# A change to a kernel

A Trainium2 kernel in raw Bass. Each change is traced through the code before it is run; then its result is given, and at the end why.

## The inputs

The reference program's inputs, by name, type and shape:

~~~text
x: float32 [1250, 1024]
src: int32 [21250]
dst: int32 [21250]
edge_type_8: int32 [21250]
edge_weight: float32 [21250]
L0_gnn_wenc: float32 [500, 1024]
L0_gnn_benc: float32 [500]
L0_gnn_wdec: float32 [1024, 500]
L0_gnn_bdec: float32 [1024]
L0_gnn_conv_weight: float32 [500, 500]
L0_gnn_lin_weight: float32 [500, 500]
L0_ffn_w1: float32 [4, 1024, 512]
L0_ffn_b1: float32 [4, 512]
L0_ffn_w2: float32 [4, 512, 1024]
L0_ffn_b2: float32 [4, 1024]
L0_ffn_wr: float32 [1024, 4]
L0_ffn_br: float32 [4]
L1_gnn_weight: float32 [8, 1024, 1024]
L1_gnn_root: float32 [1024, 1024]
L1_gnn_bias: float32 [1024]
L1_gnn_w_gate: float32 [2048, 1024]
L1_gnn_b_gate: float32 [1024]
L1_ffn_gate_w: float32 [8, 1024]
L1_ffn_gate_b: float32 [8]
L1_ffn_expert_bias: float32 [8]
L1_ffn_w1: float32 [8, 1024, 512]
L1_ffn_b1: float32 [8, 512]
L1_ffn_w2: float32 [8, 512, 1024]
L1_ffn_b2: float32 [8, 1024]
~~~

## The kernel

This version passes the check below. Parts that the changes do not touch are left out, as marked.

~~~python
from contextlib import ExitStack
import concourse.bass as bass
import numpy as np
from concourse import mybir
F32 = mybir.dt.float32
F32R = mybir.dt.float32r
BF16 = mybir.dt.bfloat16
I32 = mybir.dt.int32
U32 = mybir.dt.uint32
ALU = mybir.AluOpType
ACT = mybir.ActivationFunctionType
AX = mybir.AxisListType
P = 128
N_NODES = 1250
D = 1024
NT = -(-N_NODES // P)
NPAD = NT * P
LAST = N_NODES - (NT - 1) * P
KD = D // P
# ... lines 20 to 31 left out
SLOTS = 2 * PAIRS
# ... lines 33 to 46 left out
UNIT_END = [slots_before(j, NT) + CHANGE for j in range(3)]
assert SLOTS % RING == 0 and slots_before(3, NT) + END == SLOTS
REL = 8
# ... lines 50 to 55 stand in the diff
TSLOTS = (N_NODES + E1 * (P - 1)) // P
TTURNS = (TSLOTS - 3) // 2
TCOLS = TSLOTS + 1
# ... lines 59 to 63 left out
TOKG = [(0, 512), (512, 512), (1024, 256)]
ESLOTS = (TOP0 * N_NODES + E0 * (P - 1)) // P
# ... lines 66 to 86 left out
T_LN4 = T_U + 2 * NT
T_SLOT = T_LN4
A_ENC = 0
# ... lines 90 to 96 stand in the diff
V_PRE0 = V_ROUTE + 1
V_LIST0 = V_PRE0 + 1
V_ROOT = V_LIST0 + 1
# ... lines 100 to 107 left out
HT = NT // 2
A_REL = A_Y + 2 * NT
# ... lines 110 to 124 left out
def build(nc, a, out):
    ctx = ExitStack()
    with ctx:
        def sb(name, shape, dt=F32):
# ... lines 129 to 152 left out
        def place(name, region, shape, dt=F32, skip=0):
            return nc.alloc_sbuf_tensor_at(name, shape, dt, offset=at[region] + 4 * skip)
        X = place("X", "x", [P, NT, D])
        XT = place("XT", "xt", [P, KD, NPAD])
# ... lines 157 to 159 left out
        rows_h2 = XT[:].rearrange("p k n -> p (k n)")[:, 0:RING0 * EMBP].rearrange("p (b n) -> p b n", n=EMBP)
        XN = place("XN", "xn", [P, 2, D])
# ... lines 162 to 164 left out
        pair0 = place("pair0", "xt", [P, NT, D])
        pair1 = place("pair1", "u", [P, NT, D])
        ln2_rows = place("ln2_rows", "u", [P, NT, D])
        exp_raw = [place(f"exp_raw{i}", r, [P, 8, HALF], skip=8 * HALF) for i, r in enumerate(("xt", "u"))]
        exp_tail = [place(f"exp_tail{h}", r, [P, KH, HALF], skip=16 * HALF) for h, r in enumerate(("xt", "u"))]
        exp_w = place("exp_w", "xt", [P, 3, 20, HALF], F32R)
        exp_x = place("exp_x", "os", [P, 3, 2, KH, P], F32R)
        exp_rows = [place(f"exp_rows{b}", "xn", [P, D], skip=b * D) for b in range(2)]
        exp_h = place("exp_h", "hot", [P, HID])
        exp_hT = [place(f"exp_hT{b}", r, [P, KH, P], skip=n) for b, (r, n) in enumerate((("hot", HID), ("lists", 0)))]
        exp_b1 = place("exp_b1", "lists", [P, ESLOTS, KH], skip=HID)
        exp_gb = place("exp_gb", "lists", [P, ESLOTS, KH], skip=HID + P)
        assert ESLOTS * KH <= P and HID + P + ESLOTS * KH <= 4 * SLOTS
        exp_mine = place("exp_mine", "hot", [P, ESLOTS, E0])
        exp_pick = place("exp_pick", "hot", [P, ESLOTS, KH, E0], skip=128)
        exp_hr = [place(f"exp_hr{b}", "xn", [P, KH, P], skip=D + b * HID) for b in range(2)]
        exp_hp = [place(f"exp_hp{b}", r, [P, 2, KH, P], F32R, skip=n) for b, (r, n) in enumerate((("xn", 0), ("os", D)))]
        exp_out = [place(f"exp_out{b}", r, [P, D]) for b, r in enumerate(("b2", "os"))]
        c_kept = place("c_kept", "xt", [P, D], skip=16 * HALF)
        b2_rows = place("b2_rows", "xt", [E0, D], skip=16 * HALF + D)
        wh = place("wh", "w", [P, 8, HALF], F32R)
# ... lines 186 to 195 left out
        c21 = [place(f"c21_{b}", r, [P, HALF], skip=n) for b, (r, n) in enumerate((("hot", 0), ("hot", HALF), ("lists", 0)))]
# ... lines 197 to 200 left out
        score_rows = place("score_rows", "os", [8, NPAD])
# ... lines 202 to 253 left out
        iota_free = sb("iota_free", [P, SLOTS])
        iota_part = sb("iota_part", [P, 1])
        ident = sb("ident", [P, P])
        before = sb("before", [P, P])
# ... lines 258 to 272 left out
        hot = XN[:, 0, :].rearrange("p (c n) -> p c n", n=P)
# ... lines 274 to 283 left out
        bg_up = sb("bg_up", [P, 2, E0 * KH])
        w_route = sb("w_route", [P, KD, E0])
        b_route = sb("b_route", [P, E0])
        w_route2 = sb("w_route2", [P, KD, E1])
        b_route2 = sb("b_route2", [P, 2, E1])
        logits = sb("logits", [P, NT, 8])
        top = sb("top", [P, NT, 8])
        top_at = sb("top_at", [P, NT, 8], U32)
        top_f = sb("top_f", [P, NT, 8])
        gsm = sb("gsm", [P, 6, NT])
        pair_lane_oh = place("pair_lane_oh", "xn", [P, PT, P], F32R)
# ... lines 295 to 302 left out
        pair_key, pair_pos, pair_lane, pair_slot, pair_far, pair_tmp, pair_id, pair_k = (
# ... lines 304 to 309 left out
        exp_list = sb("exp_list", [P, ESLOTS], I32)
# ... lines 311 to 354 left out
        a_bank, v_bank, t_bank = banks[0:2], banks[2:4], banks[4:6]
        sum_bank = [banks[2], banks[3], banks[6], banks[7]]
        list_bank = banks[6]
        x4_bank, route_bank, scores4 = banks[6:8], banks[0], banks[1]
# ... lines 359 to 388 left out
        stats_ready, std_ready, xn_ready = sem("stats_ready"), sem("std_ready"), sem("xn_ready")
        t_full, t_read = sem("t_full"), sem("t_read")
        a_full, a_read = sem("a_full"), sem("a_read")
        v_full, v_read = sem("v_full"), sem("v_read")
# ... lines 393 to 403 left out
        gelu_b_ready, exp_piece_free, exp_wl_ready, exp_put1_done = map(sem, ("gelu_b_ready", "exp_piece_free", "exp_wl_ready", "exp_put1_done"))
        gate_exp_in, gate_exp_ready = sem("gate_exp_in"), sem("gate_exp_ready")
        (exp_w_in,) = sems(E0, "exp_w_in")
        pair_perm_ready, exp_list_ready, exp_at_ready = map(sem, ("pair_perm_ready", "exp_list_ready", "exp_at_ready"))
        exp_x_full, exp_xT_ready, exp_up_full, exp_h_ready = map(sem, ("exp_x_full", "exp_xT_ready", "exp_up_full", "exp_h_ready"))
# ... lines 409 to 441 left out
        exp_hb_ready, exp_hh_ready, exp_hl_ready, exp_wh_ready, c_keep_ready = agg_zero, consts_ready, scatter_ready, gelu_b_ready, list_ready
        stage_out = [(exp_h_out, 16 * (ESLOTS - ESLOTS // 2)), (b2_in, 16)]
        quad_in = dict(zip((11, 21, 12, 22), exp_w_in))
        part_in = x_in[0]
        a21_moved, A21 = iota_done, 5
        unit_last_in, UNIT_LAST = bias_in, 16
# ... lines 448 to 455 stand in the diff
            return quad_in[q], 48 + 16 * r
        def u2_free(i, r, n):
            return u2_out[i][0], u2_out[i][1] + 16 * (2 * (r - 1) + n)
# ... lines 459 to 472 left out
        def exp_rows_here(s):
            return rows_in[s % 2], SUM_ROWS[s % 2] + 16 * (s // 2 + 1)
# ... lines 475 to 496 left out
        def _(sp):
# ... lines 498 to 500 left out
            for i in range(2):
                lo, hi = (0, 4) if i == 0 else (4, NT - 1)
                sp.dma_start(X[:, lo:hi, :], tiles[:, lo:hi, :]).then_inc(x_in[i], 16)
            sp.wait_ge(pad_zero, 1)
            sp.dma_start(X[0:LAST, NT - 1, :], a["x"][(NT - 1) * P:N_NODES, :]).then_inc(x_in[2], 16)
# ... lines 506 to 526 left out
            sp.wait_ge(a_full, A_H2)
# ... lines 528 to 548 left out
            for m in range(NT):
                sp.wait_ge(xn_ready, NT + m + 1)
                sp.dma_start(xn_dram[m * P:(m + 1) * P, :], ln2_rows[:, m, :]).then_inc(xn_stored, 16)
# ... lines 552 to 558 stand in the diff
            sp.wait_ge(exp_wl_ready, 8)
            first_weights(3, raw[:])
            second_weights(0, tails)
# ... lines 562 to 568 left out
            for s in range(2, ESLOTS):
# ... lines 570 to 578 left out
                if s == ONE_EXPERT + 3:
                    sp.wait_ge(c_part_ready, E0)
# ... lines 581 to 596 left out
            for m in range(NT):
                sp.wait_ge(x_tile_ready, 2 * NT + m + 1)
                sp.dma_start(x3_dram[m * P:(m + 1) * P, :], X[:, m, :]).then_inc(x3_stored, 16)
# ... lines 600 to 614 left out
            for i in range(HT):
                sp.wait_ge(sl_ready, SL_READY + i + 1)
                sp.dma_start(s_dram[:, :, i, :].rearrange("j p n -> p j n"), stage[i % 2][:].bitcast(F32).rearrange("p j k n -> p j (k n)")).then_inc(stage_out[i % 2][0], 16)
                if i == 2:
                    sp.wait_ge(a_full, A_REL)
# ... lines 620 to 626 left out
            for r in range(1, REL):
# ... lines 628 to 636 left out
                sp.wait_ge(a_full, full_at(r, M7) + HT)
                lower_left_from(s_dram[2:4], part_in)
                sp.wait_ge(wl_ready, pieces_at(r, M5) + 5)
                if more:
# ... lines 641 to 643 left out
                    sp.wait_ge(a_full, full_at(r, M3) + HT)
# ... lines 645 to 647 left out
            sp.wait_ge(a_full, full_at(REL - 1, M3) + HT)
            lower_left_from(a21_dram, a21_moved)
            bottom = [a["L1_gnn_w_gate"][D:2 * D, h * HALF:(h + 1) * HALF] for h in range(2)]
            top = [a["L1_gnn_w_gate"][0:D, h * HALF:(h + 1) * HALF] for h in range(2)]
            def next_unit(j, src):
# ... lines 653 to 656 left out
                sp.wait_ge(v_full, V_ROOT + j * NT)
# ... lines 658 to 661 left out
            for j in range(2):
                sp.wait_ge(v_full, V_ROOT + 3 * NT + 2 * j + 6)
                for h in range(2):
                    rows = slice(4 * j * P, 4 * (j + 1) * P)
                    sp.dma_start(gate_raw[h][:, 4 * j:4 * j + 4, :], wide(top[h][rows, :])).then_inc(parts_in[2 * h + j], 16)
            for k in range(2):
                sp.wait_ge(gate0_out[k], 16 * NT)
            def store_x4(m):
                sp.dma_start(x3_dram[m * P:(m + 1) * P, :], X[:, m, :]).then_inc(x4_stored, 16)
# ... lines 671 to 683 left out
            def weights(new, loads, arrived):
                sp.sem_inc(sp_turn, 1)
# ... lines 686 to 688 left out
                with sp.Else():
                    sp.sem_inc(arrived, 16 * len(loads))
            def slot_words(s):
                at = slice(s, s + 1) if isinstance(s, int) else bass.ds(s, 1)
                return (sp.value_load(slot_exp[0:1, at], min_val=0, max_val=E1 - 1),
                        sp.value_load(slot_new[0:1, at], min_val=0, max_val=1))
# ... lines 695 to 712 left out
            sp.wait_ge(slot_exp_ready, 1)
            e, new = slot_words(1)
            load_w1(e, new, 1)
# ... lines 716 to 735 stand in the diff
            pool.wait_ge(pad_zero, 1)
            pool.iota(iota_free[:], [[1, SLOTS]], base=0, channel_multiplier=0,
                      allow_small_or_imprecise_dtypes=True).then_inc(iota_done, 1)
# ... lines 739 to 745 left out
            pool.memset(ident[:], 0.0).then_inc(iota_done, 1)
            pool.wait_ge(iota_done, 4)
            pool.affine_select(out=ident[:], in_=ident[:], compare_op=ALU.not_equal, fill=1.0, base=0,
# ... lines 749 to 765 left out
            def gather_expert(s):
                pool.indirect_dma_start(exp_rows[s % 2][:], None, xn_dram, bass.IndirectOffsetOnAxis(ap=exp_list[:, s:s + 1], axis=0)
                                        ).then_inc(exp_rows_in[s % 2], 16)
            def put_expert(s):
                pool.wait_ge(exp_out_ready, 2 * s + 2)
                pool.indirect_dma_start(pair_rows, bass.IndirectOffsetOnAxis(ap=exp_put[:, s:s + 1], axis=0), exp_out[s % 2][:], None,
# ... lines 772 to 779 stand in the diff
            for s in range(ESLOTS):
                put_expert(s)
            pool.wait_ge(inv_stored, 16)
            pool.wait_ge(a_full, A_Y + 1)
            inv_rows = inv_dram.rearrange("n (r o) -> (n r) o", o=1)
            with pool.Fori(0, SLOTS // RING) as i:
                pool.tensor_copy(at_ring[:, 0, :], l_inv_at[:, bass.ds(RING * i, RING)]).then_inc(at_ready, 1)
                pool.wait_ge(at_ready, i + 1)
                pool.sem_inc(issued, 1)
# ... lines 789 to 793 left out
                pool.sem_inc(issued, 1)
                pool.tensor_copy(l_inv[:, bass.ds(RING * i, RING)], inv_ring[:, :]).then_inc(inv_kept, 1)
                pool.wait_ge(inv_kept, i + 1)
                pool.sem_inc(issued, 1)
            pool.sem_inc(inv_listed, 1)
            pool.wait_ge(bias_u_in, 16)
            pool.wait_ge(x3_stored, 16 * NT)
            pool.wait_ge(a_full, full_at(REL - 1, M5) + HT)
# ... lines 802 to 829 left out
            pool.sem_inc(tok_out_free, 2)
            for s in range(TSLOTS):
# ... lines 832 to 840 left out
                if s >= 2:
                    pool.wait_ge(out_done[s % 2], 16 * (s // 2))
                    pool.sem_inc(tok_out_free, 1)
# ... lines 844 to 848 left out
        def _(pe):
            mm = nc.tensor.matmul
            pe.sem_inc(slot_summed, RING0)
# ... lines 852 to 865 left out
            mm(v_bank[0][:, 16:16 + NT], ones[:], pre[:, 1, :], start=True, stop=True).then_inc(v_full, 1)
# ... lines 867 to 883 left out
            for g, (lo, n) in enumerate(TOKG):
                pe.wait_ge(t_read, T_LN1 + 2 * min(NT, (lo + n) // P))
                for c in range(KE):
                    q = A_ENC + g * KE + c
                    if q >= 2:
                        pe.wait_ge(a_read, q - 1)
                    for k in range(KD):
                        last = mm(a_bank[q % 2][:, 0:n], w[:, k, c * P:(c + 1) * P], XT[:, k, lo:lo + n],
                                  start=(k == 0), stop=(k == KD - 1))
                        if k == KD - 1:
                            last.then_inc(a_full, 1)
# ... lines 895 to 899 left out
            pe.wait_ge(a_read, last_enc)
            w = unit(UNIT_CONVLIN)
            def from_h(base, k0, tiles=range(NT), between=lambda: None):
                for m in tiles:
                    q = base + m
                    pe.wait_ge(a_read, q - 1)
                    for k in range(KE):
                        last = mm(a_bank[q % 2][:], hT[:, k, m * P:(m + 1) * P], w[:, k0 + k, :],
                                  start=(k == 0), stop=(k == KE - 1))
                        if k == KE - 1:
                            last.then_inc(a_full, 1)
# ... lines 911 to 913 left out
            for s in range(SLOTS):
# ... lines 915 to 921 left out
                mm(sum_bank[s % 4][:, 0:EMBC], hot[:, s % RING, :], rows_h2[:, s % RING0, 0:EMBC], start=True, stop=True).then_inc(slot_summed, 1)
            def transpose_agg(m):
                transpose4(T_AGG + m, [agg[:, m, c * P:(c + 1) * P] for c in range(KE)])
            def decode(m):
                pe.wait_ge(t_read, T_AGG + m + 1)
                for h in range(2):
                    q = V_DEC + 2 * m + h
                    pe.wait_ge(v_read, q - 1)
                    o = v_bank[q % 2]
# ... lines 931 to 936 left out
                    last.then_inc(v_full, 1)
            def transpose_x2(m):
                pe.wait_ge(xn_ready, NT + m + 1)
                for j in range(2):
                    if m >= 1:
                        pe.wait_ge(exp_xT_ready, 2 * m + j - 1)
# ... lines 943 to 980 stand in the diff
            exp_regs = [pe.alloc_register(f"pe_exp{k}") for k in range(2)]
            def place_of(at, s):
                pe.reg_load([exp_regs[s % 2]], at[0:1, s:s + 1])
                return pe.snap(exp_regs[s % 2], min_val=0, max_val=2)
            def expert_rows(n):
                s, j = divmod(n, 2)
                if j == 0:
                    pe.wait_ge(*exp_rows_here(s))
                if n >= 2:
                    pe.wait_ge(exp_xl_ready, n - 1)
                for c in range(4):
                    last = nc.tensor.transpose(tx_bank[j][:, c * P:(c + 1) * P], exp_rows[s % 2][:, (4 * j + c) * P:(4 * j + c + 1) * P], ident[:])
                last.then_inc(exp_x_full, 1)
# ... lines 994 to 1044 left out
            pe.wait_ge(exp_at_ready, 1)
            expert_rows(0)
            expert_rows(1)
# ... lines 1048 to 1056 stand in the diff
                at = place_of(exp_down_at, s)
                for h in range(2):
                    expert_down(s, h, at)
                    if s == 0 and h == 0:
                        expert_hidden(ESLOTS - 1)
                if s == CONST_AT:
# ... lines 1063 to 1065 left out
                    for h in range(2):
                        cols = slice(h * HALF, (h + 1) * HALF)
                        mm(csum_bank[h], ones[:], c_kept[:, cols], start=True, stop=False)
                        mm(csum_bank[h], ones[0:E0, :], b2_rows[:, cols], start=False, stop=True).then_inc(csum_ready, 1)
# ... lines 1070 to 1074 left out
            for m in range(NT):
# ... lines 1076 to 1080 left out
                else:
                    pe.wait_ge(a_read, A_Y + m - 1)
# ... lines 1083 to 1093 left out
                last.then_inc(a_full, 1)
# ... lines 1095 to 1115 left out
            def bank_free(r, n):
                if n < 3:
                    pe.wait_ge(sums_read, summed_at(r) - HT + n + 3)
                elif n == 6:
                    pe.wait_ge(a_read, copied_at(r))
                elif 8 <= n < 8 + HT:
                    pe.wait_ge(a_read, copied_at(r) + n - 7)
                elif n >= 8 + HT:
                    pe.wait_ge(sums_read, summed_at(r) + n - 7 - HT)
            with pe.Fori(1, REL) as r:
                for p in range(7):
# ... lines 1127 to 1130 left out
                    for i in range(HT):
# ... lines 1132 to 1142 left out
                        last.then_inc(a_full, 1)
# ... lines 1144 to 1159 left out
            for j in range(4):
                for m in range(NT):
# ... lines 1162 to 1170 left out
                    for k in range(KD):
# ... lines 1172 to 1176 left out
                        if k == KD - 1:
                            last.then_inc(v_full, 1)
# ... lines 1179 to 1203 left out
            def transpose_scores(m):
# ... lines 1205 to 1207 left out
                nc.tensor.transpose(scores4[:, m * 8:m * 8 + E1], score_ring[0:E1, m % 2, :], ident[0:E1, 0:E1]).then_inc(score_full, 1)
            pe.wait_ge(consts_in, 16 * 7)
            transpose_u(0)
            for m in range(NT):
# ... lines 1212 to 1216 left out
                for h in range(2):
# ... lines 1218 to 1226 left out
                    last.then_inc(v_full, 1)
# ... lines 1228 to 1240 left out
            mm(b[:, 16:16 + E1], ones[:], pre[:, 1, 0:E1], start=True, stop=True).then_inc(v_full, 1)
# ... lines 1242 to 1246 left out
            last.then_inc(v_full, 1)
# ... lines 1248 to 1293 left out
        def _(act):
# ... lines 1295 to 1369 left out
            in_raw = [raw[:, k, :] for k in range(KD)]
# ... lines 1371 to 1702 left out
            new, next_new = new_experts(0)
# ... lines 1704 to 1707 left out
            def act_slot(i, b):
                new, next_new = new_experts(2 * i + (2 - b))
# ... lines 1710 to 1722 left out
            new = act.snap(new_regs[0], min_val=0, max_val=1)
            hidden_high(last_s, 0)
            act.wait_ge(tok_w2_in[0], 32 * (TTURNS + 2))
# ... lines 1726 to 1728 left out
        def _(dve):
            v = nc.vector
            steps = [0]
            def link(ins):
                steps[0] += 1
                ins.then_inc(dve_step, 1)
                dve.wait_ge(dve_step, steps[0])
# ... lines 1736 to 1740 left out
            def second_part(low, high, n, ready):
                dve.wait_ge(*ready)
                v.tensor_tensor(low, t_bank[n % 2][:].rearrange("p (q n) -> p q n", q=4), high.bitcast(F32),
                                ALU.subtract).then_inc(t_read, 1)
            def x_low(m):
                for j in range(2):
                    n = T_LN3 + 2 * m + j
                    part = (slice(None), m, slice(4 * j, 4 * j + 4), slice(None))
                    second_part(xl[part], xh[part], n, (xh_ready, NT + n - T_LN3 + 1))
            def tile_scale(m, base):
                dve.wait_ge(std_tile_ready, base + m + 1)
                link(v.reciprocal(rstd[:, m:m + 1], std[:, m:m + 1]))
                v.scalar_tensor_tensor(nmr[:, m:m + 1], mv[:, m, 0:1], -1.0, rstd[:, m:m + 1], ALU.mult, ALU.mult).then_inc(rstd_tile_ready, 1)
            def sort(key, groups, cols, onehot, cum, pos, bank, full, tmp, far, between=lambda: None, rows=P, least=0):
                gs = slice(0, groups)
                shape = [P, groups, cols]
# ... lines 1757 to 1770 left out
                v.tensor_tensor(pre[:, 1, gs], pre[:, 0, gs], pre[:, 2, gs], ALU.subtract).then_inc(counts_ready, 1)
                between()
                dve.wait_ge(v_full, full + 1)
# ... lines 1774 to 1781 left out
                v.sem_inc(v_read, 1)
# ... lines 1783 to 1787 left out
                else:
                    for g in range(groups):
                        part = slice(g * cols, (g + 1) * cols)
# ... lines 1791 to 1800 left out
            v.sem_inc(wl_ready, 1)
# ... lines 1802 to 1813 left out
            def first_ln():
                for m in range(NT):
                    if m in (0, 4, NT - 1):
                        dve.wait_ge(x_in[(0, 4, NT - 1).index(m)], 16)
# ... lines 1818 to 1835 left out
            v.sem_inc(scatter_ready, 1)
            dve.wait_ge(list_zero, 16)
            def permute(t, k, first=False):
# ... lines 1839 to 1843 left out
                v.tensor_scalar(perm_val[:, k, SLOTS:2 * SLOTS], perm_iota, col(e_slot), col(e_w), ALU.is_equal,
                                ALU.mult).then_inc(perm_ready, 1)
# ... lines 1846 to 1860 left out
            v.sem_inc(list_ready, 1)
            def make_hots(lo):
# ... lines 1863 to 1869 left out
                v.tensor_tensor(hot1[:, ks, :], iota(P), wide(col(l_row), P), ALU.is_equal).then_inc(hot1_ready, 1)
# ... lines 1871 to 1887 left out
            for lo in range(0, SLOTS, BATCH):
                if lo in LIN_AT:
                    m = LIN_AT.index(lo)
                    dve.wait_ge(slot_added, lo)
                    dve.wait_ge(a_full, A_LIN + m + 1)
                    v.tensor_tensor(agg[:, m, :], a_bank[(A_LIN + m) % 2][:], agg[:, m, :], ALU.add).then_inc(a_read, 1)
                    dve.wait_ge(a_read, A_LIN + m + 1)
                    if m == 0:
                        dve.wait_ge(bias_in, 16)
                    link(v.tensor_tensor(X[:, m, :], X[:, m, :], b_dec, ALU.add))
                add_slots(lo)
                if lo + RING < SLOTS:
                    make_hots(lo + RING)
                if lo in range(DEC_L_AT, DEC_L_AT + 16, BATCH):
                    for i in range((lo - DEC_L_AT) // 2, (lo - DEC_L_AT) // 2 + 2):
                        k, h = divmod(i, 2)
                        dve.wait_ge(wh_ready, 8 * SPLIT_DEC + i + 1)
                        v.tensor_tensor(dec_l[:, k, h, :], dec_raw[:, k, h, :], dec_h[:, k, h, :].bitcast(F32), ALU.subtract).then_inc(wl_ready, 1)
            dve.wait_ge(slot_added, SLOTS)
            v.sem_inc(agg_ready, 1)
            link(v.tensor_scalar(count[:], agg[:, :, EMBC:EMBP], 1.0, None, ALU.max))
# ... lines 1909 to 1922 stand in the diff
                    dve.wait_ge(v_full, q + 1)
                    v.tensor_tensor(X[:, m, cols], X[:, m, cols], v_bank[q % 2][:], ALU.add).then_inc(v_read, 1)
                dve.wait_ge(v_read, V_DEC + 2 * m + 2)
                if m == NT - 1:
# ... lines 1927 to 1934 stand in the diff
                    expert_low_count[0] += 1
                    dve.wait_ge(exp_wh_ready, 1 + expert_low_count[0])
                    v.tensor_tensor(exp_w[:, at, 8 + k, :], src[k], exp_w[:, at, k, :].bitcast(F32), ALU.subtract).then_inc(exp_wl_ready, 1)
            in_raw = [raw[:, k, :] for k in range(KD)]
            in_tails = [exp_tail[k // KH][:, k % KH, :] for k in range(KD)]
            in_place = [[exp_raw[at][:, k, :] for k in range(KD)] for at in range(2)]
            v.tensor_scalar(pair_far[:], iota_free[:, 0:PT], 0.0, NOWHERE, ALU.mult, ALU.add)
# ... lines 1942 to 1964 stand in the diff
                last = v.tensor_tensor(pair_key[:, k * NT:(k + 1) * NT], top_f[:, :, k], tok_pad[:], ALU.add)
            link(last)
            def gate_values():
# ... lines 1968 to 1970 left out
                link(v.tensor_tensor(gsm[:, 4, :], gsm[:, 3, :], gsm[:, 1, :], ALU.mult))
            sort(pair_key[:], E0, PT, pair_hot[:], pair_cum[:], pair_pos[:], v_bank[V_PRE0 % 2], V_PRE0, pair_tmp[:], pair_far[:], gate_values, least=E0)
# ... lines 1973 to 1975 left out
            v.tensor_copy(pair_lane[:], pair_t[:, 0, :])
            link(v.tensor_copy(pair_slot[:], pair_t[:, 1, :]))
            def per_pair(ap, n):
                return ap.unsqueeze(2).broadcast_to([P, PT, n])
            def numbers(n):
                return iota_free[:, 0:n].unsqueeze(1).broadcast_to([P, PT, n])
# ... lines 1982 to 1988 stand in the diff
            wrap = pair_past.rearrange("p s g -> p (s g)")
            v.tensor_scalar(wrap[:, 0:ESLOTS], pair_sum[:], 3.0, 3.0, ALU.is_ge, ALU.mult)
            link(v.tensor_scalar(wrap[:, ESLOTS:2 * ESLOTS], pair_sum[:], 2.0, 3.0, ALU.is_ge, ALU.mult))
# ... lines 1992 to 2016 stand in the diff
            def expert_x_low(n):
                dve.wait_ge(exp_xT_ready, 2 * NT + n + 1)
                v.tensor_tensor(exp_x[:, n % 3, 1, :, :], tx_bank[n % 2][:].rearrange("p (q n) -> p q n", q=4),
                                exp_x[:, n % 3, 0, :, :].bitcast(F32), ALU.subtract).then_inc(exp_xl_ready, 1)
            def add_bias(s):
# ... lines 2022 to 2024 left out
                v.tensor_tensor(exp_hT[s % 2][:], th_bank[:].rearrange("p (c n) -> p c n", c=KH),
                                exp_b1[:, s, :].unsqueeze(2).broadcast_to([P, KH, P]), ALU.add).then_inc(exp_hm_ready, 1)
            def take_bias(s):
                dve.wait_ge(*hid_here(s))
                v.tensor_tensor(exp_hr[s % 2][:], exp_hr[s % 2][:],
                                exp_gb[:, s, :].unsqueeze(2).broadcast_to([P, KH, P]), ALU.subtract).then_inc(exp_hb_ready, 1)
            def hidden_low(s):
                dve.wait_ge(exp_hh_ready, 1 + s + 1)
                v.tensor_tensor(exp_hp[s % 2][:, 1, :, :], exp_hr[s % 2][:], exp_hp[s % 2][:, 0, :, :].bitcast(F32),
                                ALU.subtract).then_inc(exp_hl_ready, 1)
            def constant_part(e, k, src):
                dve.wait_ge(exp_w_in[e], 48)
                for h in range(2):
                    gelu_b = bg_up[:, 1, KH * e + k:KH * e + k + 1]
                    if e + k == 0:
                        last = v.tensor_scalar(c_bank[h], src[h * KH + k], gelu_b, None, ALU.mult)
                    else:
                        last = v.scalar_tensor_tensor(c_bank[h], src[h * KH + k], gelu_b, c_bank[h], ALU.mult, ALU.add)
# ... lines 2043 to 2046 left out
                    dve.wait_ge(c_part_ready, e + 1)
            def add_constants(tiles):
                dve.wait_ge(csum_ready, 2)
                for m in tiles:
# ... lines 2051 to 2070 stand in the diff
                    expert_low(in_raw, 2, range(4, KD))
                if UP_PARTS1_AT <= s < UP_PARTS1_AT + KH:
                    constant_part(1, s - UP_PARTS1_AT, in_raw)
                if s in (TWICE, TWICE + 1):
                    expert_low(in_tails, 1, range(4 * (s - TWICE), 4 * (s - TWICE) + 4))
# ... lines 2076 to 2079 left out
            expert_low(in_raw, 2, range(KD))
# ... lines 2081 to 2116 left out
            def sums(i, steps):
                def part(x, m, c):
                    return x[:, m, KE * c:KE * (c + 1), :].bitcast(F32)
                lo, hi = i, HT + i
# ... lines 2121 to 2127 left out
                if 1 in steps:
# ... lines 2129 to 2133 left out
                    v.tensor_tensor(s4, s4, part(xl, lo, 1), ALU.add).then_inc(s_ready, 1)
# ... lines 2135 to 2143 left out
            def quad_l(r, p):
                src = {M1: quad11, M2: quad21, M6: quad11, M7: quad12, M4: quad21, M5: quad11, M3: quad22}[p]
                for k in range(KE):
                    dve.wait_ge(wh_ready, pieces_at(r, p) + k + 1)
                    if r == 1 and p == M1:
                        if k < KE - 1:
                            dve.wait_ge(w_free, W_FREE_REL - 7 + KE + k + 1)
                        else:
                            dve.wait_ge(a_full, A_REL)
                    v.tensor_tensor(sq_l[:, k, :], src[:, k, :], sq_h[:, k, :].bitcast(F32), ALU.subtract).then_inc(wl_ready, 1)
# ... lines 2154 to 2158 left out
            def sum_into(dst, r, p, i, other):
                dve.wait_ge(a_full, full_at(r, p) + i + 1)
# ... lines 2161 to 2172 left out
            for r in range(1, REL):
                for p in range(7):
# ... lines 2175 to 2186 left out
                    for i in range(HT):
                        if i == HT - 1:
# ... lines 2189 to 2192 left out
                            else:
                                v.sem_inc(wl_ready, 8 * SPLIT_ROOT - pieces_at(REL, M1))
                                for k in range(KD):
# ... lines 2196 to 2201 left out
                                    v.tensor_tensor(wl[:, k, :], raw[:, k, :], wh[:, k, :].bitcast(F32), ALU.subtract).then_inc(wl_ready, 1)
                        if p == M2:
# ... lines 2204 to 2208 left out
                            dve.wait_ge(a_read, copied_at(r) + i + 1)
# ... lines 2210 to 2230 left out
            def serve(s):
                dve.wait_ge(high_ready, s + 1)
                v.scalar_tensor_tensor(low_y[s % RING1][:], rows_y[s % RING1][:], l_inv[:, s:s + 1],
                                       high_y[s % 3][:].bitcast(F32), ALU.mult, ALU.subtract).then_inc(low_ready, 1)
# ... lines 2235 to 2240 left out
            def evict(q, added):
# ... lines 2242 to 2244 left out
                dve.wait_ge(v_full, V_ROOT + q + 1)
# ... lines 2246 to 2264 left out
            for j in range(4):
# ... lines 2266 to 2271 left out
                for i in range(CHANGE if j < 3 else END):
# ... lines 2273 to 2276 left out
                    if i == CHANGE - AHEAD - 1 and j < 3:
                        for k in range(KD):
                            dve.wait_ge(wh_ready, 8 * (SPLIT_ROOT + j + 1) + (k + 1))
                            v.tensor_tensor(wl[:, k, :], unit_raw[:, k, :], wh[:, k, :].bitcast(F32), ALU.subtract).then_inc(wl_ready, 1)
# ... lines 2281 to 2289 left out
            def u_low(m):
                for j in range(2):
                    part = (slice(None), m % 2, slice(4 * j, 4 * j + 4), slice(None))
# ... lines 2293 to 2366 left out
            listed = v_bank[V_LIST2 % 2][:, 0:TCOLS]
# ... lines 2368 to 2377 left out
            def rows_low(s):
                for j in range(2):
                    part = (slice(None), slice(4 * j, 4 * j + 4), slice(None))
# ... lines 2381 to 2415 left out
            new, next_new = new_experts(0)
# ... lines 2417 to 2421 left out
            def dve_slot(i, b):
                s = 2 * i + (2 - b)
                new, next_new = new_experts(s)
# ... lines 2425 to 2436 left out
            new = dve.snap(dve_news[0], min_val=0, max_val=1)
# ... lines 2438 to 2446 left out
    def padded(a, shape, fill=0):
# ... lines 2448 to 2467 left out
~~~

## The check

Each version is built for the chip and then run in the instruction-level simulator with its race detector on. The run must end, and the outputs must be finite and agree with the reference within bounds. A version can fail by a data race, a semaphore race, a deadlock, NaN or inf, wrong values, a read of memory that it has not written, or a refusal by the build. The simulator fills memory that was never written with NaN and refuses most reads of bytes that still belong to an earlier tile. The race detector takes semaphore waits and drains, with what follows from them, as order. Queue order serves between TensorE's matmuls and transposes, except in the row-tile case below; on another engine it does not order a compute instruction's write after an earlier compute instruction's read, whatever the distance. It also counts as data races, when nothing orders them, two engines on one PSUM bank and 32-partition quadrant, reads included; two matmuls from different row tiles of one tiling mode into one bank and quadrant; and two Pool instructions in which different Q7 cores both read or both write the same 16 partitions, the cores being counted from each operand's start partition. A wait on an engine's compute instruction covers its earlier compute instructions. Most reads of SBUF or PSUM bytes last written under another tensor's name are refused, padding included.

## Change 1, to the kernel above

~~~diff
--- before.py
+++ after.py
@@ -50,6 +50,7 @@
 E0 = 4
 TOP0 = 2
 PT = TOP0 * NT
+LANE_PARTS = 4
 HID = 512
 KH = HID // P
 E1 = 8
@@ -90,7 +91,7 @@
 A_H2 = A_ENC + KE * len(TOKG)
 A_LIN = A_H2 + NT
 A_ROUTE = A_LIN + NT
-A_Y = A_ROUTE + len(TOKG)
+A_Y = A_ROUTE + NT
 V_PRE = 0
 V_DEC = 1
 V_ROUTE = V_DEC + 2 * NT
@@ -448,8 +449,9 @@
         x4_full, xT4_ready, X4 = exp_x_full, exp_xT_ready, 2 * NT + 2 * ESLOTS
         route_full, ROUTED = exp_up_full, ESLOTS
         score_kept, SCORED = csum_read, 2 * NT
-        score_full, FULL_SCORES = stats_ready, 0
+        score_full, FULL_SCORES = stats_ready, NT - 1
         score_read, SCORES_READ = gate_exp_in, 1
+        score0_read = std_ready
         gate0_kept, b_gate_in, gate0_biased = perm_ready, list_zero, hot1_ready
         G_KEPT, G_IN, G_BIASED = PERMUTED, 16, SLOTS // BATCH
         def quad_here(q, r):
@@ -552,7 +554,7 @@
             sp.wait_ge(xn_stored, 16 * NT)
             sp.wait_ge(exp_x_full, 2 * NT)
             first_weights(1, exp_raw[1][:])
-            sp.wait_ge(a_full, A_ROUTE + len(TOKG))
+            sp.wait_ge(a_full, A_ROUTE + NT)
             first_weights(2, exp_raw[0][:])
             sp.wait_ge(*exp_rows_here(0))
             sp.wait_ge(*exp_rows_here(1))
@@ -716,20 +718,25 @@
             load_b1(e, 1)
             load_w2(e, new, 1)
             load_b2(e, 1)
-            def slot_loads(i, b):
+            def next_w1(i, b):
                 e, new = slot_words(2 * i + (2 + b))
                 sp.wait_ge(tok_w1l_ready, 16 * i + (8 * b + 9))
                 load_w1(e, new, b)
+            def slot_loads(i, b, ahead=True):
+                e, new = slot_words(2 * i + (2 + b))
                 sp.wait_ge(tok_h_ready, 2 * i + (b + 1))
                 load_b1(e, b)
+                if ahead:
+                    next_w1(i if b == 0 else i + 1, 1 - b)
                 sp.wait_ge(tok_w2l_ready, 16 * i + (8 * b + 9))
                 load_w2(e, new, b)
                 sp.wait_ge(tok_xb_ready, 2 * i + (b + 1))
                 load_b2(e, b)
+            next_w1(0, 0)
             with sp.Fori(0, TTURNS) as i:
                 slot_loads(i, 0)
                 slot_loads(i, 1)
-            slot_loads(TTURNS, 0)
+            slot_loads(TTURNS, 0, ahead=False)
         @block.gpsimd
         def _(pool):
             pool.memset(X[96:P, NT - 1, :], 0.0).then_inc(pad_zero, 1)
@@ -772,8 +779,9 @@
                                         bounds_check=TOP0 * NPAD - 1, oob_is_err=False).then_inc(put_done[s % 2], 16)
             pool.wait_ge(exp_list_ready, 1)
             pool.wait_ge(xn_stored, 16 * NT)
-            for s in range(2):
-                gather_expert(s)
+            gather_expert(0)
+            pool.wait_ge(*exp_rows_here(0))
+            gather_expert(1)
             for s in range(2, ESLOTS):
                 pool.wait_ge(exp_x_full, 2 * NT + 2 * s - 2)
                 gather_expert(s)
@@ -943,38 +951,50 @@
                     for c in range(4):
                         last = nc.tensor.transpose(banks[6 + j][:, c * P:(c + 1) * P], ln2_rows[:, m, (4 * j + c) * P:(4 * j + c + 1) * P], ident[:])
                     last.then_inc(exp_x_full, 1)
-            def route(g):
-                lo, cnt = TOKG[g]
-                pe.wait_ge(exp_xT_ready, 2 * ((lo + cnt) // P))
-                pe.wait_ge(a_read, A_ROUTE + g - 1)
+            def route(m):
+                pe.wait_ge(exp_xT_ready, 2 * m + 2)
+                if m >= 1:
+                    pe.wait_ge(a_read, A_ROUTE + m - 1)
                 for k in range(KD):
-                    last = mm(a_bank[(A_ROUTE + g) % 2][0:E0, 0:cnt], w_route[:, k, :], XT[:, k, lo:lo + cnt],
-                              start=(k == 0), stop=(k == KD - 1))
+                    last = mm(route_bank[0:E0, (m % 2) * P:(m % 2 + 1) * P], w_route[:, k, :], XT[:, k, m * P:(m + 1) * P], start=(k == 0), stop=(k == KD - 1))
                 last.then_inc(a_full, 1)
+            def transpose_scores0(m):
+                pe.wait_ge(a_read, A_ROUTE + m + 1)
+                if m >= 1:
+                    pe.wait_ge(score0_read, m)
+                turned = nc.tensor.transpose(scores4[:, m * 8:m * 8 + E0], score_rows[0:E0, m * P:(m + 1) * P], ident[0:E0, 0:E0])
+                if m < NT - 1:
+                    turned.then_inc(score_full, 1)
+                else:
+                    turned.then_inc(v_full, 1)
             pe.wait_ge(agg_ready, 1)
             transpose_agg(0)
-            for m in range(NT + 2):
+            for m in range(NT + 1):
                 if m + 1 < NT:
                     transpose_agg(m + 1)
                 if m < NT:
                     decode(m)
                 if m >= 2:
                     transpose_x2(m - 2)
-                if m in (6, NT, NT + 1):
-                    route((6, NT, NT + 1).index(m))
-            q = V_ROUTE
-            pe.wait_ge(a_read, A_ROUTE + len(TOKG))
-            for m in range(NT):
-                last = nc.tensor.transpose(v_bank[q % 2][:, m * 8:m * 8 + E0], score_rows[0:E0, m * P:(m + 1) * P], ident[0:E0, 0:E0])
-            last.then_inc(v_full, 1)
+                if m >= 3:
+                    route(m - 3)
+                if m >= 4:
+                    transpose_scores0(m - 4)
+            route(NT - 2)
+            transpose_x2(NT - 1)
+            transpose_scores0(NT - 3)
+            transpose_scores0(NT - 2)
+            route(NT - 1)
+            transpose_scores0(NT - 1)
             pe.wait_ge(counts_ready, 2)
             pe.wait_ge(v_read, V_PRE0 - 1)
             b = v_bank[V_PRE0 % 2]
             mm(b[:, 0:E0], before[:], pre[:, 1, 0:E0], start=True, stop=True)
             mm(b[:, 16:16 + E0], ones[:], pre[:, 1, 0:E0], start=True, stop=True).then_inc(v_full, 1)
-            pe.wait_ge(pair_perm_ready, 1)
             pe.wait_ge(v_read, V_LIST0 - 1)
             for t in range(PT):
+                if t % (PT // LANE_PARTS) == 0:
+                    pe.wait_ge(pair_perm_ready, t // (PT // LANE_PARTS) + 1)
                 last = mm(v_bank[V_LIST0 % 2][:, 0:2 * ESLOTS], pair_lane_oh[:, t, :], pair_val[:, t, :, :].rearrange("p j s -> p (j s)"),
                           start=(t == 0), stop=(t == PT - 1))
             last.then_inc(v_full, 1)
@@ -1048,9 +1068,11 @@
             for s in range(ESLOTS):
                 at = place_of(exp_up_at, s)
                 for j in range(2):
-                    if s + 1 < ESLOTS:
+                    if 1 <= s < ESLOTS - 1:
                         expert_rows(2 * s + 2 + j)
                     expert_up(s, j, at)
+                    if s == 0:
+                        expert_rows(2 + j)
                     if j == 0 and s >= 1:
                         expert_hidden(s - 1)
             for s in range(ESLOTS):
@@ -1909,14 +1931,26 @@
             v.reciprocal(count[:], count[:]).then_inc(inv_ready, 1)
             def agg_low(m):
                 second_part(agg_l[:, m % 2, :, :], agg_h[:, m % 2, :, :], T_AGG + m, (xh_ready, m + 1))
-            def keep_route(g):
-                lo, cnt = TOKG[g]
-                dve.wait_ge(a_full, A_ROUTE + g + 1)
-                v.tensor_copy(score_rows[0:E0, lo:lo + cnt], a_bank[(A_ROUTE + g) % 2][0:E0, 0:cnt]).then_inc(a_read, 1)
+            def keep_route(m):
+                dve.wait_ge(a_full, A_ROUTE + m + 1)
+                v.tensor_copy(score_rows[0:E0, m * P:(m + 1) * P], route_bank[0:E0, (m % 2) * P:(m % 2 + 1) * P]).then_inc(a_read, 1)
+            def choose0(m):
+                if m < NT - 1:
+                    dve.wait_ge(score_full, m + 1)
+                else:
+                    dve.wait_ge(v_full, V_ROUTE + 1)
+                v.tensor_tensor(logits[:, m, 0:E0], scores4[:, m * 8:m * 8 + E0], b_route[:], ALU.add).then_inc(score0_read, 1)
+                dve.wait_ge(score0_read, m + 1)
+                link(v.max(top[:, m, :], logits[:, m, :]))
+                return v.max_index(top_at[:, m, :], top[:, m, :], logits[:, m, :])
             agg_low(0)
             for m in range(NT):
                 if m + 1 < NT:
                     agg_low(m + 1)
+                if m >= 4:
+                    keep_route(m - 4)
+                if m >= 5:
+                    choose0(m - 5)
                 for h in range(2):
                     q = V_DEC + 2 * m + h
                     cols = slice(h * HALF, (h + 1) * HALF)
@@ -1927,8 +1961,6 @@
                     link(v.tensor_scalar(X[:, m, :], X[:, m, :], pad_mask[:], None, ALU.mult))
                 ln_stats(m).then_inc(x_tile_ready, 1)
                 tile_scale(m, NT)
-                if m == NT - 2:
-                    keep_route(0)
             expert_low_count = [0]
             def expert_low(src, at, pieces):
                 for k in pieces:
@@ -1942,23 +1974,15 @@
             for k in range(TOP0):
                 v.tensor_copy(pair_id[:, k * NT:(k + 1) * NT], tok_id[:])
                 v.tensor_scalar(pair_k[:, k * NT:(k + 1) * NT], tok_id[:], 0.0, float(k), ALU.mult, ALU.add)
-            expert_low(in_raw, 2, range(0, 3))
-            keep_route(1)
-            expert_low(in_raw, 2, range(3, KD))
-            keep_route(2)
-            q = V_ROUTE
-            dve.wait_ge(v_full, q + 1)
-            scores = v_bank[q % 2][:, 0:NT * 8].rearrange("p (m e) -> p m e", e=8)
-            for m in range(NT):
-                last = v.tensor_tensor(logits[:, m, 0:E0], scores[:, m, 0:E0], b_route[:], ALU.add)
+            for m in range(NT - 4, NT - 1):
+                keep_route(m)
+                choose0(m - 1)
+            expert_low(in_raw, 2, range(0, 4))
+            choose0(NT - 2)
+            keep_route(NT - 1)
+            last = choose0(NT - 1)
             link(last)
             v.sem_inc(v_read, 1)
-            for m in range(NT):
-                last = v.max(top[:, m, :], logits[:, m, :])
-            link(last)
-            for m in range(NT):
-                last = v.max_index(top_at[:, m, :], top[:, m, :], logits[:, m, :])
-            link(last)
             link(v.tensor_copy(top_f[:], top_at[:]))
             v.tensor_tensor(gsm[:, 0, :], top[:, :, 1], top[:, :, 0], ALU.subtract).then_inc(gate_exp_in, 1)
             for k in range(TOP0):
@@ -1982,7 +2006,11 @@
             link(v.tensor_tensor(pair_in_slot, numbers(ESLOTS), per_pair(pair_slot[:], ESLOTS), ALU.is_equal))
             v.tensor_tensor(pair_val[:, :, 0, :], pair_in_slot, per_pair(pair_id[:], ESLOTS), ALU.mult)
             v.tensor_tensor(pair_val[:, :, 1, :], pair_in_slot, per_pair(pair_k[:], ESLOTS), ALU.mult)
-            v.tensor_tensor(pair_lane_oh[:], numbers(P), per_pair(pair_lane[:], P), ALU.is_equal).then_inc(pair_perm_ready, 1)
+            for part in range(LANE_PARTS):
+                ts = slice(part * PT // LANE_PARTS, (part + 1) * PT // LANE_PARTS)
+                shape = [P, PT // LANE_PARTS, P]
+                v.tensor_tensor(pair_lane_oh[:, ts, :], iota_free[:, 0:P].unsqueeze(1).broadcast_to(shape),
+                                pair_lane[:, ts].unsqueeze(2).broadcast_to(shape), ALU.is_equal).then_inc(pair_perm_ready, 1)
             link(v.tensor_tensor(pair_past, iota_free[:, 0:ESLOTS].unsqueeze(2).broadcast_to([P, ESLOTS, E0 - 1]),
                                  pre[:, 5, 0:E0 - 1].unsqueeze(1).broadcast_to([P, ESLOTS, E0 - 1]), ALU.is_ge))
             link(v.tensor_reduce(pair_sum[:], pair_past, AX.X, ALU.add))
@@ -1992,25 +2020,18 @@
             v.scalar_tensor_tensor(exp_up_at[:], wrap[:, 0:ESLOTS], 2.0, pair_sum[:], ALU.add, ALU.subtract)
             link(v.scalar_tensor_tensor(exp_down_at[:], pair_sum[:], 1.0, wrap[:, ESLOTS:2 * ESLOTS], ALU.add, ALU.subtract))
             v.sem_inc(exp_at_ready, 1)
-            dve.wait_ge(gelu_b_ready, 1)
             link(v.tensor_tensor(exp_mine[:], pair_sum[:].unsqueeze(2).broadcast_to([P, ESLOTS, E0]),
                                  iota_free[:, 0:E0].unsqueeze(1).broadcast_to([P, ESLOTS, E0]), ALU.is_equal))
-            for j, mine in enumerate((exp_b1, exp_gb)):
-                for c in range(KH):
-                    of_c = bg_up[:, j, :].rearrange("p (e c) -> p c e", e=E0)[:, c, :].unsqueeze(1).broadcast_to([P, ESLOTS, E0])
-                    last = v.tensor_tensor(exp_pick[:, :, c, :], exp_mine[:], of_c, ALU.mult)
-                link(last)
-                link(v.tensor_reduce(mine[:].rearrange("p s c -> p (s c)"), exp_pick[:].rearrange("p s c e -> p (s c) e"), AX.X, ALU.add))
-            expert_low(in_place[1], 1, range(0, 1))
+            expert_low(in_raw, 2, range(4, 6))
             dve.wait_ge(v_full, V_LIST0 + 1)
             listed = v_bank[V_LIST0 % 2][:, 0:ESLOTS]
-            v.tensor_scalar(exp_list[:], listed, 1.0, 0.0, ALU.subtract, ALU.max)
+            link(v.tensor_scalar(exp_list[:], listed, 1.0, 0.0, ALU.subtract, ALU.max))
+            v.sem_inc(exp_list_ready, 1)
             link(v.tensor_scalar(pair_sum[:], listed, 0.0, float(1 << 14), ALU.is_equal, ALU.mult))
             link(v.scalar_tensor_tensor(pair_sum[:], v_bank[V_LIST0 % 2][:, ESLOTS:2 * ESLOTS], 1.0, pair_sum[:], ALU.mult, ALU.add))
             link(v.scalar_tensor_tensor(pair_sum[:], listed, float(TOP0), pair_sum[:], ALU.mult, ALU.add))
             link(v.tensor_scalar(exp_put[:], pair_sum[:], float(TOP0), None, ALU.subtract))
             v.sem_inc(v_read, 1)
-            v.sem_inc(exp_list_ready, 1)
             def piece_l(unit, k):
                 dve.wait_ge(wh_ready, 8 * unit + (k + 1))
                 v.tensor_tensor(wl[:, k, :], raw[:, k, :], wh[:, k, :].bitcast(F32), ALU.subtract).then_inc(wl_ready, 1)
@@ -2051,20 +2072,34 @@
                     for h in range(2):
                         cols = slice(h * HALF, (h + 1) * HALF)
                         v.tensor_tensor(X[:, m, cols], X[:, m, cols], csum_bank[h], ALU.add).then_inc(csum_read, 1)
-            expert_low(in_place[1], 1, range(1, KD))
-            expert_low(in_place[0], 0, range(0, 2))
+            def slot_biases():
+                dve.wait_ge(gelu_b_ready, 1)
+                for j, mine in enumerate((exp_b1, exp_gb)):
+                    for c in range(KH):
+                        of_c = bg_up[:, j, :].rearrange("p (e c) -> p c e", e=E0)[:, c, :].unsqueeze(1).broadcast_to([P, ESLOTS, E0])
+                        last = v.tensor_tensor(exp_pick[:, :, c, :], exp_mine[:], of_c, ALU.mult)
+                    link(last)
+                    link(v.tensor_reduce(mine[:].rearrange("p s c -> p (s c)"), exp_pick[:].rearrange("p s c e -> p (s c) e"), AX.X, ALU.add))
+            expert_low(in_raw, 2, range(6, KD))
+            expert_low(in_place[1], 1, range(0, 4))
             expert_x_low(0)
             expert_x_low(1)
-            expert_low(in_place[0], 0, range(2, KD))
+            expert_low(in_place[1], 1, range(4, KD))
             for s in range(ESLOTS):
                 if s + 1 < ESLOTS:
                     expert_x_low(2 * s + 2)
+                if s == 0:
+                    slot_biases()
+                if s == 1:
+                    expert_low(in_place[0], 0, range(0, 4))
                 if s == ONE_EXPERT - 1:
                     expert_low(in_raw, 2, range(0, 4))
                 if s >= 1:
                     add_bias(s - 1)
                 if s + 1 < ESLOTS:
                     expert_x_low(2 * s + 3)
+                if s == 1:
+                    expert_low(in_place[0], 0, range(4, KD))
                 if UP_PARTS_AT <= s < UP_PARTS_AT + KH:
                     constant_part(0, s - UP_PARTS_AT, in_tails)
                 if s == ONE_EXPERT - 1:
~~~

### Trace

1. The diff, in order.
 - `LANE_PARTS = 4`; `A_Y = A_ROUTE + NT`, which moves the a_full/a_read numbering.
 - `FULL_SCORES = NT - 1`, and `score0_read = std_ready`, an already allocated semaphore.
 - sp: the `first_weights(2, ...)` wait becomes `A_ROUTE + NT`; `next_w1` is pulled ahead in the token slots.
 - pool: `gather_expert(1)` now follows the arrival of rows 0.
 - PE: `route(m)` per tile into `route_bank` (banks[0]), `transpose_scores0(m)` into `scores4` (banks[1]), a new loop order, four waits on `pair_perm_ready`, and `expert_rows(2 + j)` moved after `expert_up` at s == 0.
 - DVE: `keep_route(m)`, `choose0(m)`, lane one-hot in four parts, exp_list signalled earlier, `slot_biases` and `expert_low` calls moved.

2. Constants. NT = 10, E0 = 4, PT = 20. Route numbers now run from A_ROUTE to A_ROUTE+9, and each `route` gives one a_full and each `keep_route` one a_read: 10 of each, so A_Y = A_ROUTE + 10 is consistent. The sp wait `A_ROUTE + NT` is met by route(9). The counts agree.

3. Who uses banks[0] and banks[1]? `a_bank = banks[0:2]` and `route_bank, scores4 = banks[0], banks[1]`. Their last earlier users are the A_LIN outputs. DVE adds these into agg with `then_inc(a_read, 1)` before `v.sem_inc(agg_ready, 1)`, and PE waits `agg_ready` before the new loop. So entry into both banks is ordered, even with no a_read wait in route(0).

4. scores4, bank 1. PE: `if m >= 1: pe.wait_ge(score0_read, m)` before transpose m. DVE: choose0(m-1) raises score0_read to m after its read of scores4. Trip m = 1: the wait is for 1, choose0(0) done. Trip 5: wait 5, choose0(4) done. Trip 9: wait 9, choose0(8) done. The reads of choose0(m) follow `score_full >= m + 1`, or `v_full >= V_ROUTE + 1` for m = 9. PE writes and DVE reads of bank 1 strictly alternate, so there is no overlap.

5. route_bank, bank 0. The write is `route_bank[0:E0, (m % 2) * P:(m % 2 + 1) * P]`, so both column halves lie in the same bank: columns 0-127 and 128-255 of fp32 are bytes 0-1023 of one 2 KiB bank, on partitions 0-3, quadrant 0. DVE reads the same bank and quadrant in `keep_route(m)`. The PE guard is `pe.wait_ge(a_read, A_ROUTE + m - 1)`. After keep_route(k), a_read is A_ROUTE + k + 1, so the guard proves keep_route(m-2) done. Question: does anything put keep_route(m-1) before route(m)? In the old code consecutive groups alternated between two banks and the m-2 distance was enough. Here the halves share a bank, and the Trainium skill's PSUM page states that TensorE write against VectorE read on one bank and quadrant collides even at disjoint columns.

6. By hand, middle of the loop. PE trip m = 6: route(3), then transpose_scores0(2), which waits `a_read >= A_ROUTE + 3`, keep_route(2) done. Trip m = 7: transpose_agg(8), decode(7), transpose_x2(5), route(4). DVE trip 7: agg_low(8), keep_route(3), choose0(2), then the evictions of decode(7). decode(7) waits v_read for evictions of tile 6 and agg_low(7), all in DVE trip 6, before keep_route(3). transpose_x2(5) waits `xn_ready >= NT + 6`, which descends from tile_scale(5), in DVE trip 5. route(4) itself waits exp_xT_ready 10 and a_read A_ROUTE + 3. None of these printed waits covers keep_route(3). The ACT lines are left out; a dependence of the XT copy of tile 4 on a DVE step of trip 7 would be needed to close this case.

7. The end of the loop, where no decode remains. PE trip m = 10: transpose_x2(8), route(7), transpose_scores0(6); after the loop `route(NT - 2)`, which is route(8). transpose_scores0(6) waits a_read A_ROUTE + 7 (keep_route(6)) and score0_read 6 (choose0(5)). route(8) waits exp_xT_ready 18 and a_read A_ROUTE + 7. DVE after its loop: keep_route(6), choose0(5), keep_route(7), choose0(6). keep_route(7) starts when a_full reaches A_ROUTE + 8, from route(7). The score transpose 6 and route(8) are then issued with no wait for keep_route(7). The read of columns 128-255 of bank 0 and the matmul write to columns 0-127 may coincide. An XT copy of tile 8 needs no DVE result later than the last layer-norm work, as printed. So the pair route(8) write / keep_route(7) read is unordered. route(9), by contrast, follows transpose_scores0(8), which waits A_ROUTE + 9, so that pair is ordered.

8. Deadlock around these. PE trip 4 waits for keep_route(0); DVE trip 4 reaches it after agg_low(5), whose transposes PE has already issued at the head of trip 4. At the end, transposes 7 and 8 need keep_route(7), (8) and choose0(6), (7), all ahead of the blocking `choose0(8)` on DVE; beyond what these wait for, route(9) needs only the XT copy. No cycle in the printed lines.

9. Lane parts: 20 / 4 = 5 columns each; PE waits at t = 0, 5, 10, 15 for 1, 2, 3, 4. The increments are four in order on DVE. This part matches.

10. Token weights. TSLOTS = (1250 + 1016) // 128 = 17, TTURNS = 7. `next_w1(0, 0)` loads slot 2; the last trip's b = 1 calls next_w1(7, 0), slot 16; the tail passes `ahead=False`. Each slot 2 to 16 gets its w1 once, and each load still waits tok_w1l_ready with the same formula.

11. The expert gather: exp_list is linked before exp_list_ready, and pool gathers rows 0, then rows 1 into the other buffer. `expert_rows(2 + j)` at s == 0 keeps the order of n. DVE supplies expert_x_low(2) in its s = 0 trip after x_low 0 and 1, so expert_up(0, 1) is not held up by it.

12. Weighing. The counts, the list changes and the load order hold in the printed lines. What remains is bank 0 of steps 5 to 7: a guard two tiles back over two halves of one bank. It is on every schedule unordered for route(8) against keep_route(7), and probably for earlier pairs. The forecast is a PSUM bank conflict reported by the race detector.

Verdict before the run: it fails with a data race (chance of passing: 8 in 100).

### Result

The version failed with a data race.

~~~text
PsumBankConflict: PSUM bank conflict (core 0): PE WRITE(pair0) and the earlier DVE READ(pair0) both use PSUM bank 0, partitions 0-31, and nothing orders them: the earlier instruction is DVE instruction #673 and engine PE is only synchronized with DVE instructions through #666.
Prior Instruction I-24625 : DVE TensorCopy wait:S[a_full]>=33 out=[dt.float32@score_rows_108_set:[[1280, 4], [1, 128]]] in=[dt.float32@pair0_set:[[1024, 4], [1, 128]]]  update:S[a_read]++1
Current Instruction I-4855 :  PE Matmult wait:S[a_read]>=32 out=[dt.float32@pair0_set+128:[[1024, 4], [1, 128]]] in=[dt.float32@XT_50_set+128:[[10240, 128], [1, 128]], dt.float32@w_route_set:[[32, 128], [1, 4]]] start_tensor_calc=True stop_tensor_calc=False tile_size=(128, 32) tile_position=(0, 0) 
~~~

## Trying a fix

Step 5 found this guard. With A_ROUTE likely 32, the message pairs route(1), PE waiting `a_read` >= 32, with keep_route(0), DVE #673 waiting `a_full` >= 33; PE knows DVE only through #666. It is an earlier pair than step 7's. The wait must cover keep_route(m - 1).

~~~diff
--- before.py
+++ after.py
@@ -955,5 +955,5 @@
                 pe.wait_ge(exp_xT_ready, 2 * m + 2)
                 if m >= 1:
-                    pe.wait_ge(a_read, A_ROUTE + m - 1)
+                    pe.wait_ge(a_read, A_ROUTE + m)
                 for k in range(KD):
                     last = mm(route_bank[0:E0, (m % 2) * P:(m % 2 + 1) * P], w_route[:, k, :], XT[:, k, m * P:(m + 1) * P], start=(k == 0), stop=(k == KD - 1))
~~~

Each route(m) now follows keep_route(m - 1), so writes and reads of bank 0 alternate. No cycle appears: keep_route(m - 1) needs only route(m - 1) and work issued before it, and transpose_scores0(m - 1), next on PE, already waits for the same count. The count is unchanged. The main risk is a hidden fault: `slot_biases` now runs later, and `exp_pick` shares region "hot" with `exp_h`, whose writer is not printed. Chance of passing: 70 in 100.

The patched version failed with a data race.

~~~text
RaceCondition: Single-core race (core 0)
WRITE(exp_h_69) without proper synchronization with prior op READ(exp_mine_74) which is DVE instruction #842, but this WRITE is only synchronized with DVE instructions through #828.
Prior Instruction I-24939 : DVE TensorTensor out=[dt.float32@exp_pick_75_set+12:[[368, 128], [16, 23], [1, 4]]] in=[dt.float32@exp_mine_74_set:[[92, 128], [1, 92]], dt.float32@bg_up_set+19:[[32, 128], [0, 23], [4, 4]]] op=AluOpType.mult  update:S[dve_step]++1
Current Instruction I-17786 : ACT Activation wait:S[exp_up_full]>=1 out=[dt.float32@exp_h_69_set:[[512, 128], [1, 512]]] in=[dt.float32@pair0_set:[[1024, 128], [1, 512]], 0, 1, 0] func=ActivationFunctionType.Copy  update:S[exp_h_ready]++1
~~~

### A second try, on top of the first

The bank 0 fault is gone and one that it hid shows. DVE #842 reads `exp_mine` for `exp_pick` column c = 3, j = 1, in `slot_biases`; ACT, waiting `exp_up_full` >= 1, writes `exp_h` knowing DVE only through #828. `exp_mine`, `exp_pick` (floats 128 to 495) and `exp_h` (512 floats) all lie in region "hot". The change moved the bias work behind expert_x_low(0) and (1), the last DVE results that slot 0's product needs, so nothing holds `exp_h` back. The reduce after #842 is exposed too. A repair can finish the bias work before a DVE signal on which slot 0 depends. expert_x_low(1) is the latest such place: expert_up(0, 1) reads its result before `exp_up_full` rises, likely with a wait on `exp_xl_ready`. The exp_list signal stays early.

~~~diff
--- before.py
+++ after.py
@@ -2084,4 +2084,5 @@
             expert_low(in_place[1], 1, range(0, 4))
             expert_x_low(0)
+            slot_biases()
             expert_x_low(1)
             expert_low(in_place[1], 1, range(4, KD))
@@ -2089,6 +2090,4 @@
                 if s + 1 < ESLOTS:
                     expert_x_low(2 * s + 2)
-                if s == 0:
-                    slot_biases()
                 if s == 1:
                     expert_low(in_place[0], 0, range(0, 4))
~~~

The linked reduces precede expert_x_low(1), so its signal carries every read and write of `exp_mine` and `exp_pick` to PE, and `exp_up_full` carries them to ACT before it writes `exp_h`. No count changes. `gelu_b_ready` >= 1 is met already, since the earlier expert_low calls waited for higher values of that shared semaphore, so no cycle arises. Left are the unprinted wait in expert_up and further hidden faults, such as the later expert_low of place 0. Chance of passing: 80 in 100.

The patched version passed the check.

The pass confirms that both conflicts are gone; the patched version was not run on a chip. The guard cures the bank conflict and lets a route matmul overlap no read of the previous tile. Moving `slot_biases()` cures the second fault but gives up its place behind `expert_x_low(1)`; the wait in `expert_up` was guessed. "next on PE" fails for route(8), where `transpose_x2(NT - 1)` comes first, and for route(9), where transpose_scores0(8) stands before it. keep_route(m - 1) can also need `transpose_agg(m + 4)`, issued after route(m - 1).

## Why change 1 failed

The deciding rule stands in the first message and in the Trainium skill's PSUM page: two engines must be ordered per bank and 32-partition quadrant, even at disjoint columns. In the passing kernel `a_bank[(A_ROUTE + g) % 2]` put consecutive groups in different banks, so a guard two back was enough. A chip would be harmed if the accesses overlap: that page reports a collision error and mostly wrong data for the reader.

The second rule: tensors placed over the same bytes need their last reads on one engine ordered before another engine's write. Before the change the bias work stood ahead of `expert_x_low(0)`, whose result slot 0 needs.

The trace in hindsight. Step 5 decided it. Steps 6 and 7 follow later pairs, `route(4)` and `route(8)`, while the run stopped at `route(1)` against `keep_route(0)`, which has the same cause. Step 6 left its pair open because ACT lines are not printed; the message settles that doubt for the first pair. The later pairs were never reported by themselves, but the guard is the same line for all. One gap was real: step 1 lists the moved `slot_biases` and step 11 treats the experts' order, yet no step tests the bias work against `exp_h` in the region "hot". So "What remains is bank 0" in step 12 was too narrow. The run of the first try reported that race, and the patched version passed.

To carry over. When a double buffer moves from two PSUM banks to two halves of one bank in the same 32-partition quadrant, recount the guard of each TensorE write: it must prove the previous reader done, not the one two back. When work moves later, check which tensors share its bytes.
